# Reordering the per-pass body: TR_RING order, transposes of the next batch, split H groups, and the matching orders on the tensor, scalar, vector and pool engines

A Trainium2 kernel in raw Bass, reviewed for correctness before it was run.

## The reference

~~~python
import numpy as np
import jax
import jax.numpy as jnp
def _softmax(x, axis=-1):
    return jax.nn.softmax(x, axis=axis)
def _gelu(x):
    return jax.nn.gelu(x, approximate=True)
def _silu(x):
    return jax.nn.silu(x)
def _sigmoid(x):
    return jax.nn.sigmoid(x)
def _layernorm(x, axis=-1, eps=1e-05):
    m = jnp.mean(x, axis=axis, keepdims=True)
    v = jnp.var(x, axis=axis, keepdims=True)
    return (x - m) / jnp.sqrt(v + eps)
def _scatter_add(tgt, idx, src, axis=0):
    return tgt.at[idx].add(src)
def _segment_sum(src, seg, n):
    return jax.ops.segment_sum(src, seg, n)
kernel_name = 'mk_sandwich_d1_jaxref_r2_2f6a4d'
def setup_inputs(seed: int=0):
    np.random.seed(seed)
    _w = jnp.asarray
    def _L0_attn_setup():
        import jax, jax.numpy as jnp
        import numpy as np
        D_MODEL = 512
        D_STATE = 128
        key = jax.random.key(seed)
        ks = jax.random.split(key, 16)
        dm, ds = (D_MODEL, D_STATE)
        def lin(kw, kb, out_f, in_f):
            bound = 1.0 / np.sqrt(in_f)
            W = jax.random.uniform(kw, (out_f, in_f), jnp.float32, -bound, bound)
            b = jax.random.uniform(kb, (out_f,), jnp.float32, -bound, bound)
            return (W, b)
        x = jax.random.normal(ks[0], (8, 1024, dm), jnp.float32)
        A = jax.random.normal(ks[1], (ds, ds), jnp.float32) * 0.05
        B_w, B_b = lin(ks[2], ks[3], ds, dm)
        C_w, C_b = lin(ks[4], ks[5], dm, ds)
        D_w, D_b = lin(ks[6], ks[7], dm, dm)
        s_w1, s_b1 = lin(ks[8], ks[9], dm // 2, dm)
        s_w2, s_b2 = lin(ks[10], ks[11], ds, dm // 2)
        g_w, g_b = lin(ks[12], ks[13], dm, dm)
        return {'x': x, 'A': A, 'B_w': B_w, 'B_b': B_b, 'C_w': C_w, 'C_b': C_b, 'D_w': D_w, 'D_b': D_b, 's_w1': s_w1, 's_b1': s_b1, 's_w2': s_w2, 's_b2': s_b2, 'g_w': g_w, 'g_b': g_b}
    _L0_attn_in = _L0_attn_setup()
    def _L0_ffn_setup():
        import jax, jax.numpy as jnp
        import numpy as np
        D_MODEL = 512
        EXPERT_DIM = 256
        N_EXPERTS = 8
        TOP_K = 2
        def _sq_relu(h):
            return jnp.square(jax.nn.relu(h))
        key = jax.random.key(seed)
        ks = jax.random.split(key, 6)
        s = 0.02
        x = jax.random.normal(ks[0], (2, 1024, D_MODEL), dtype=jnp.float32)
        Ws1 = jax.random.normal(ks[1], (D_MODEL, EXPERT_DIM), dtype=jnp.float32) * s
        Ws2 = jax.random.normal(ks[2], (EXPERT_DIM, D_MODEL), dtype=jnp.float32) * s
        W1 = jax.random.normal(ks[3], (N_EXPERTS, D_MODEL, EXPERT_DIM), dtype=jnp.float32) * s
        W2 = jax.random.normal(ks[4], (N_EXPERTS, EXPERT_DIM, D_MODEL), dtype=jnp.float32) * s
        Wr = jax.random.normal(ks[5], (D_MODEL, N_EXPERTS), dtype=jnp.float32) * s
        return {'x': x, 'Ws1': Ws1, 'Ws2': Ws2, 'W1': W1, 'W2': W2, 'Wr': Wr}
    _L0_ffn_in = _L0_ffn_setup()
    _d = {'L0_attn_x': _L0_attn_in['x'], 'L0_attn_A': _L0_attn_in['A'], 'L0_attn_B_w': _L0_attn_in['B_w'], 'L0_attn_B_b': _L0_attn_in['B_b'], 'L0_attn_C_w': _L0_attn_in['C_w'], 'L0_attn_C_b': _L0_attn_in['C_b'], 'L0_attn_D_w': _L0_attn_in['D_w'], 'L0_attn_D_b': _L0_attn_in['D_b'], 'L0_attn_s_w1': _L0_attn_in['s_w1'], 'L0_attn_s_b1': _L0_attn_in['s_b1'], 'L0_attn_s_w2': _L0_attn_in['s_w2'], 'L0_attn_s_b2': _L0_attn_in['s_b2'], 'L0_attn_g_w': _L0_attn_in['g_w'], 'L0_attn_g_b': _L0_attn_in['g_b'], 'L0_ffn_Ws1': _L0_ffn_in['Ws1'], 'L0_ffn_Ws2': _L0_ffn_in['Ws2'], 'L0_ffn_W1': _L0_ffn_in['W1'], 'L0_ffn_W2': _L0_ffn_in['W2'], 'L0_ffn_Wr': _L0_ffn_in['Wr']}
    _x0 = _d['L0_attn_x']
    _d['L0_attn_x'] = jax.random.normal(jax.random.fold_in(jax.random.key(seed), 1), (8, 1024, 512), dtype=_x0.dtype)
    del _x0
    return _d
def reference(L0_attn_x, L0_attn_A, L0_attn_B_w, L0_attn_B_b, L0_attn_C_w, L0_attn_C_b, L0_attn_D_w, L0_attn_D_b, L0_attn_s_w1, L0_attn_s_b1, L0_attn_s_w2, L0_attn_s_b2, L0_attn_g_w, L0_attn_g_b, L0_ffn_Ws1, L0_ffn_Ws2, L0_ffn_W1, L0_ffn_W2, L0_ffn_Wr):
    def _L0_attn_ref(x, A, B_w, B_b, C_w, C_b, D_w, D_b, s_w1, s_b1, s_w2, s_b2, g_w, g_b):
        import jax, jax.numpy as jnp
        import numpy as np
        D_MODEL = 512
        D_STATE = 128
        s = jax.nn.sigmoid(jax.nn.silu(jnp.einsum('btd,hd->bth', x, s_w1) + s_b1) @ s_w2.T + s_b2)
        Bt = jnp.einsum('btd,sd->bts', x, B_w) + B_b
        u = Bt * s
        h0 = jnp.zeros((x.shape[0], A.shape[0]), x.dtype)
        def step(h, u_t):
            h = h @ A.T + u_t
            return (h, h)
        _, hs = jax.lax.scan(step, h0, jnp.swapaxes(u, 0, 1))
        hs = jnp.swapaxes(hs, 0, 1)
        y = jnp.einsum('bts,ds->btd', hs, C_w) + C_b + jnp.einsum('btd,ed->bte', x, D_w) + D_b
        gate = jax.nn.sigmoid(jnp.einsum('btd,ed->bte', x, g_w) + g_b)
        return y * gate
    def _L0_ffn_ref(x, Ws1, Ws2, W1, W2, Wr):
        import jax, jax.numpy as jnp
        import numpy as np
        D_MODEL = 512
        EXPERT_DIM = 256
        N_EXPERTS = 8
        TOP_K = 2
        def _sq_relu(h):
            return jnp.square(jax.nn.relu(h))
        shape = x.shape
        xf = x.reshape(-1, D_MODEL)
        out_shared = _sq_relu(xf @ Ws1) @ Ws2
        logits = xf @ Wr
        top_vals, top_idx = jax.lax.top_k(logits, TOP_K)
        rw = jax.nn.softmax(top_vals.astype(jnp.float32), axis=-1).astype(x.dtype)
        onehot = jax.nn.one_hot(top_idx, N_EXPERTS, dtype=x.dtype)
        prob = jnp.einsum('tk,tke->te', rw, onehot)
        prob = jnp.trunc(prob)
        h = _sq_relu(jnp.einsum('td,edf->tef', xf, W1))
        y = jnp.einsum('tef,efd->ted', h, W2)
        out_routed = jnp.einsum('ted,te->td', y, prob)
        return (out_shared + out_routed).reshape(shape)
    x = L0_attn_x
    x = x + _layernorm(_L0_attn_ref(_layernorm(x, axis=-1), L0_attn_A, L0_attn_B_w, L0_attn_B_b, L0_attn_C_w, L0_attn_C_b, L0_attn_D_w, L0_attn_D_b, L0_attn_s_w1, L0_attn_s_b1, L0_attn_s_w2, L0_attn_s_b2, L0_attn_g_w, L0_attn_g_b), axis=-1)
    x = x + _layernorm(_L0_ffn_ref(_layernorm(x, axis=-1), L0_ffn_Ws1, L0_ffn_Ws2, L0_ffn_W1, L0_ffn_W2, L0_ffn_Wr), axis=-1)
    return x
_drawn_inputs = setup_inputs
def setup_inputs(seed=0):
    import zlib
    import numpy as np
    out = dict(_drawn_inputs(seed))
    spreads = {}
    factors = {'L0_attn_B_b': 5.509, 'L0_attn_s_b1': 55.607, 'L0_attn_s_b2': 8.0, 'L0_attn_g_b': 6.637}
    for name, (base, spread) in spreads.items():
        noise = np.random.default_rng([zlib.crc32(name.encode()), seed]).standard_normal(out[name].shape)
        drawn = base * np.exp(spread * noise) if base else spread * noise
        out[name] = jnp.asarray(drawn.astype(out[name].dtype))
    for name, factor in factors.items():
        out[name] = (out[name] * factor).astype(out[name].dtype)
    return out
~~~

## The kernel before

This version passed the check below.

Parts that the change does not touch are left out, as marked.

~~~python
from contextlib import ExitStack
import concourse.bass as bass
from concourse import mybir
ALU = mybir.AluOpType
ACT = mybir.ActivationFunctionType
AX = mybir.AxisListType
F32 = mybir.dt.float32
F32R = mybir.dt.float32r
I32 = mybir.dt.int32
P = 128
EPS = 1e-5
def build(nc, x, A, AT, BwT, Bb, CwT, Cb, DwT, Db, s1T, s1b, s2T, s2b, gwT, gb, Ws1, Ws2, W1, W2, Wr, eye, out):
    NB, T, D = x.shape
    NS = A.shape[0]
    NE, _, FH = W1.shape
    KD = D // P
    KF = FH // P
    L = T // P
    MS = 4
    NM = L // MS
    assert NS == P and D == 512 and FH == 256 and L == 8 and T == P * L
    x_v = x.rearrange("b (c j) d -> b c j d", j=L)
    out_v = out.rearrange("b (c j) d -> b c j d", j=L)
    x1_dram = nc.dram_tensor("x1_scratch", [NB, T, D], F32).ap()
    x1_v = x1_dram.rearrange("b (c j) d -> b c j d", j=L)
    with ExitStack() as ctx:
        def sb(name, shape, dt=F32):
            return ctx.enter_context(nc.sbuf_tensor(name, shape, dt))
        def sem(name):
            return ctx.enter_context(nc.semaphore(name))
# ... lines 31 to 39 left out
        RC = 2 * NE
# ... lines 41 to 62 left out
        POW = [1, 2, 3, 4, 5, 6, 7, 8, 16, 24, 32, 64, 96, 128, 256, 384, 512]
# ... lines 64 to 84 left out
        TR = [ctx.enter_context(nc.psum_tensor(f"TR{i}", [P, 512], F32)) for i in range(2)]
        TM = [ctx.enter_context(nc.psum_tensor(f"TM{i}", [P, 512], F32)) for i in range(3)]
        FM = [ctx.enter_context(nc.psum_tensor(f"FM{i}", [P, 512], F32)) for i in range(2)]
        SC = ctx.enter_context(nc.psum_tensor("SC", [P, 512], F32))
        BODY = dict(g_done=L, scan_done=12, y_done=L, t_done=L, w1_done=NM * KF, r_done=NM, rt_done=NM, w2_done=L,
# ... lines 90 to 94 left out
        PREP = dict(ft_done=L, h_done=NM * KF, b_done=NM, s_done=NM,
# ... lines 96 to 98 left out
        S = {n: sem(n) for n in (*BODY, *PREP)}
# ... lines 100 to 112 left out
        EDGE = {n: sem("routed_" + n) for n in (
            "x_in", "o_ok", "o_st", "w_in0", "w_in1", "w_free", "ws_in", "var", "rs", "xn", "tr", "xt", "lg", "d", "e",
            "pr", "h", "hr", "hr1", "y", "acc")}
        def body_at(name, b, i=0):
            k = BODY[name]
            return b * k + (k if k == 16 else i + 1)
        def prep_at(name, n, i=0):
            k = PREP[name]
            return n * k + (k if k == 16 else i + 1)
# ... lines 122 to 134 left out
        PA = u_f[:, 384:512]
        PP = [sg[:, 0:128], sg[:, 128:256]]
        brow, grow = hf[:, 0, :], hf[:, 1, :]
        BIAS_ROWS = [(0, Cb, brow), (32, Cb, brow), (64, Db, brow), (96, Db, brow), (0, gb, grow), (32, gb, grow)]
        def kt(ap, n):
            return ap.rearrange("p (k n) -> p k n", n=n)
        R_hi = f2_hi[:, 0:KD * RC].rearrange("p (k c) -> p k c", c=RC)
        F2H = f2_hi[:, KD * RC:]
        SPLITS = [("s1", s1_w[0][:, :], s1_w[1][:, :]), ("b", b_w[0][:, :], b_w[1][:, :]),
                  ("s2", s2_w[0][:, :], s2_w[1][:, :]),
                  ("g", g_w[0][:, :], g_w[1][:, :]), ("d", d_w[0][:, :], d_w[1][:, :]),
                  ("c", c_w[0][:, :], c_w[1][:, :]),
                  ("f1", f1_w[0][:, :], f1_w[1][:, :]), ("f2", F2H, f2_lo[:, :])]
        GROUP = {"s1": 0, "b": 0, "s2": 0, "r": 0, "g": 1, "d": 2, "c": 3, "f1": 3, "f2": 3}
        LOADS = {0: 9, 1: 1, 2: 1, 3: 3}
        TM_RING = (3, ["g0", "g1", "z4", "z5", "g2", "z6", "z7", "g3", "y0", "g4", "y1", "g5", "y2", "g6", "y3", "g7",
                       "y4", "y5", "y6", "y7", "z0", "z1", "z2", "z3"])
        FM_RING = (2, ["w10", "w11", "r1", "h00", "h01", "b0", "s0", "w00", "w01", "r0", "h10", "h11", "b1", "s1"])
        TR_RING = (2, ["t0", "t1", "f0", "t2", "f1", "f2", "f3", "t3", "t4", "t5", "f4", "f5", "t6", "f6", "f7", "t7"])
        HF_RING = (2, ["w10", "w11", "r1", "h00", "h01", "w00", "w01", "r0", "h10", "h11"])
        for size, order in (TM_RING, FM_RING, TR_RING, HF_RING):
            assert len(order) % size == 0
        TAIL = {"w10", "w11", "r1", "z4", "z5", "z6", "z7"}
        PREPS = {"f", "h", "b", "s"}
        def shift(name):
            return -1 if name in TAIL else 1 if name[0] in PREPS else 0
        def slot(ring, name):
            size, order = ring
            return order.index(name) % size
        def before(ring, name, rep):
            size, order = ring
            i, back = order.index(name), 0
            while True:
                i -= size
# ... lines 169 to 174 left out
        def tm_bank(name):
            return TM[slot(TM_RING, name)]
        def fm_bank(name):
            return FM[slot(FM_RING, name)]
        def tr_bank(name):
# ... lines 180 to 191 left out
        TM_FREED = {"g": "gate_ok", "y": "v_ok", "z": "zn_ok"}
        FM_FREED = {"w": "relu_ok", "r": "lg_ok", "h": "h1_ok", "b": "u_ok", "s": "s_ok"}
        TR_FREED = {"t": "t_lo", "f": "ft_lo"}
        HF_FREED = {"w": "h2lo_ok", "r": "rt_done", "h": "h1lo_ok"}
        NT = NB * L
# ... lines 197 to 219 left out
        def _(eng):
            eng.dma_start(xin[:, :, :], x_v[0]).then_inc(S["xin_ld"], 16)
            eng.dma_start(kt(raw["s1"], FH), s1T.rearrange("(k p) n -> p k n", p=P)).then_inc(w_ld[0], 16)
            eng.dma_start(kt(raw["b"], NS), BwT.rearrange("(k p) n -> p k n", p=P)).then_inc(w_ld[0], 16)
            eng.dma_start(kt(raw["s2"], NS), s2T.rearrange("(k p) n -> p k n", p=P)).then_inc(w_ld[0], 16)
# ... lines 225 to 233 left out
            for row, src, dst in BIAS_ROWS:
                eng.dma_start(dst[row:row + 1, :], src[None, :]).then_inc(w_ld[4], 16)
            eng.dma_start(comb[0:NE, :], eye[0:NE, 0:NE]).then_inc(w_ld[4], 16)
            eng.dma_start(comb[NE:RC, :], eye[0:NE, 0:NE]).then_inc(w_ld[4], 16)
            eng.dma_start(kt(raw["d"], D), DwT.rearrange("(k p) n -> p k n", p=P)).then_inc(w_ld[2], 16)
            eng.dma_start(raw["c"], CwT).then_inc(w_ld[3], 16)
            eng.dma_start(kt(raw["f1"], FH), Ws1.rearrange("(k p) n -> p k n", p=P)).then_inc(w_ld[3], 16)
            eng.dma_start(kt(raw["f2"], D), Ws2.rearrange("(k p) n -> p k n", p=P)).then_inc(w_ld[3], 16)
            eng.wait_ge(setup_act, 8)
            eng.wait_ge(setup_dve, 8)
            def one_pass(b, rep):
                if rep + 1 < NB:
                    eng.wait_ge(S["ft_done"], prep_at("ft_done", b, L - 1))
                    eng.dma_start(xin[:, :, :], x_v[b + 1]).then_inc(S["xin_ld"], 16)
                for m in range(NM):
                    js = slice(m * MS, (m + 1) * MS)
                    if rep > 0:
                        if m == NM - 1:
                            eng.wait_ge(S["out_ok"], body_at("out_ok", b - 1, L - 1))
                            eng.dma_start(out_v[b - 1][:, js, :], work[:, js, :]).then_inc(S[f"out_st{m}"], 16)
                        eng.wait_ge(S["x1_st" + str(m)], body_at("x1_st" + str(m), b - 1))
                        if m < NM - 1:
# ... lines 256 to 293 left out
        def _(eng):
# ... lines 295 to 326 left out
            def scan_step(b, rep, i):
                if i == 0:
                    eng.wait_ge(S["u_ok"], prep_at("u_ok", b, NM - 1))
                    if rep > 0:
                        eng.wait_ge(S["top_ok"], body_at("top_ok", b - 1, 0))
# ... lines 332 to 375 left out
            def T(b, rep, j):
                wait_free(eng, TR_RING, f"t{j}", b, rep, TR_FREED)
                eng.wait_ge(S["xn2_ok"], body_at("xn2_ok", b, j))
                transposes(tr_bank(f"t{j}"), work[:, j, :]).then_inc(S["t_done"], 1)
            def FT(b, rep, j):
                wait_free(eng, TR_RING, f"f{j}", b, rep, TR_FREED)
                eng.wait_ge(S["xn_ok"], prep_at("xn_ok", b + 1, j))
                transposes(tr_bank(f"f{j}"), xin[:, j, :]).then_inc(S["ft_done"], 1)
            def W1f(b, rep, m, f):
                name = f"w{m}{f}"
                i = b + shift(name)
                if f == 0:
                    eng.wait_ge(S["t_hi"], body_at("t_hi", i, m * MS + MS - 1))
                    eng.wait_ge(S["t_lo"], body_at("t_lo", i, m * MS + MS - 1))
                wait_free(eng, FM_RING, name, b, rep, FM_FREED)
                for k in range(KD):
                    o = k * FH + f * P
# ... lines 393 to 395 left out
            def R(b, rep, m):
                wait_free(eng, FM_RING, f"r{m}", b, rep, FM_FREED)
                for k in range(KD):
                    w = f2_hi[:, k * RC:k * RC + P]
# ... lines 400 to 402 left out
            def RT(b, rep, m):
# ... lines 404 to 415 left out
                    r = eng.matmul(SC[:, s * NE:(s + 1) * NE], lg[:, s * P:(s + 1) * P], comb[:, :],
                                   start=True, stop=True)
                r.then_inc(S["rt_done"], 1)
            def W2(b, rep, j):
                m, s = divmod(j, MS)
                i = b + shift(f"z{j}")
                if s == 0:
                    eng.wait_ge(S["h2hi_ok"], body_at("h2hi_ok", i, KF * m + KF - 1))
                    eng.wait_ge(S["h2lo_ok"], body_at("h2lo_ok", i, KF * m + KF - 1))
                wait_free(eng, TM_RING, f"z{j}", b, rep, TM_FREED)
                for f in range(KF):
                    c = slice(s * P, (s + 1) * P)
                    r = mm3(tm_bank(f"z{j}")[:, :], (h2_hi[:, f, c], h2_lo[:, f, c]),
                            (F2H[:, f * D:(f + 1) * D], f2_lo[:, f * D:(f + 1) * D]), f == 0, f == KF - 1)
                r.then_inc(S["w2_done"], 1)
            def H(b, rep, m):
                eng.wait_ge(S["ft_hi"], prep_at("ft_hi", b + 1, m * MS + MS - 1))
                eng.wait_ge(S["ft_lo"], prep_at("ft_lo", b + 1, m * MS + MS - 1))
                js = slice(m * MS, (m + 1) * MS)
                for f in range(KF):
                    name = f"h{m}{f}"
                    wait_free(eng, FM_RING, name, b, rep, FM_FREED)
                    for k in range(KD):
                        o = k * FH + f * P
                        r = mm3(fm_bank(name)[:, :], [w[:, o:o + P] for w in s1_w],
                                (xT_hi[:, js, k, :], xT_lo[:, js, k, :]), k == 0, k == KD - 1)
                    r.then_inc(S["h_done"], 1)
            def B(b, rep, m):
                js = slice(m * MS, (m + 1) * MS)
                wait_free(eng, FM_RING, f"b{m}", b, rep, FM_FREED)
                for k in range(KD):
                    r = mm3(fm_bank(f"b{m}")[:, :], [w[:, k * NS:(k + 1) * NS] for w in b_w],
                            (xT_hi[:, js, k, :], xT_lo[:, js, k, :]), k == 0, k == KD - 1)
                r.then_inc(S["b_done"], 1)
            def SG(b, rep, m):
                wait_free(eng, FM_RING, f"s{m}", b, rep, FM_FREED)
                eng.wait_ge(S["h1hi_ok"], prep_at("h1hi_ok", b + 1, KF * m + KF - 1))
                eng.wait_ge(S["h1lo_ok"], prep_at("h1lo_ok", b + 1, KF * m + KF - 1))
                for f in range(KF):
                    r = mm3(fm_bank(f"s{m}")[:, :], [w[:, f * NS:(f + 1) * NS] for w in s2_w],
                            (h1_hi[:, f, :], h1_lo[:, f, :]), f == 0, f == KF - 1)
                r.then_inc(S["s_done"], 1)
# ... lines 458 to 478 left out
                    W2(*a, 6)
                scan_step(*a, 10)
                if tail:
                    W2(*a, 7)
                scan_step(*a, 11)
                G(*a, 3)
                if tail:
                    RT(*a, 1)
            def body(b, rep):
                a = (b, rep)
                prep = rep + 1 < NB
                Y(*a, 0)
                G(*a, 4)
                Y(*a, 1)
                G(*a, 5)
                Y(*a, 2)
                T(*a, 0)
                G(*a, 6)
                Y(*a, 3)
                T(*a, 1)
                G(*a, 7)
                if prep:
                    FT(*a, 0)
                Y(*a, 4)
                T(*a, 2)
                if prep:
                    FT(*a, 1)
                    FT(*a, 2)
                    FT(*a, 3)
                    H(*a, 0)
                T(*a, 3)
                Y(*a, 5)
                if prep:
                    B(*a, 0)
                    SG(*a, 0)
                W1f(*a, 0, 0)
                W1f(*a, 0, 1)
                R(*a, 0)
                Y(*a, 6)
                T(*a, 4)
                RT(*a, 0)
                Y(*a, 7)
                T(*a, 5)
                W2(*a, 0)
                W2(*a, 1)
                if prep:
                    FT(*a, 4)
                W2(*a, 2)
                W2(*a, 3)
                if prep:
                    FT(*a, 5)
                T(*a, 6)
                if prep:
                    FT(*a, 6)
                    FT(*a, 7)
                    H(*a, 1)
                T(*a, 7)
                if prep:
                    B(*a, 1)
                    SG(*a, 1)
            eng.wait_ge(setup_act, 9)
            eng.wait_ge(setup_dve, 11)
            for m in range(NM):
                for j in range(m * MS, (m + 1) * MS):
                    FT(-1, -1, j)
                H(-1, -1, m)
                B(-1, -1, m)
                SG(-1, -1, m)
            tail_and_scan(0, 0)
            body(0, 0)
            with eng.Fori(1, NB - 1) as b:
                tail_and_scan(b, 1)
                body(b, 1)
            tail_and_scan(NB - 1, NB - 1)
            body(NB - 1, NB - 1)
            for f in range(KF):
                W1f(NB, NB, 1, f)
            R(NB, NB, 1)
            for j in range(MS, L):
                W2(NB, NB, j)
            RT(NB, NB, 1)
# ... lines 560 to 587 left out
        def _(eng):
# ... lines 589 to 593 left out
            def gate(b, rep, j):
# ... lines 595 to 598 left out
                eng.activation(work[:, j, :], tm_bank(f"g{j}")[:, :], ACT.Sigmoid).then_inc(S["gate_ok"], 1)
            def hs(b, rep, j):
                if j < L - 1:
                    eng.wait_ge(S["scan_ok"], body_at("scan_ok", b, 5 + j))
# ... lines 603 to 605 left out
                eng.activation(hs_hi[:, j % 2, :], src, ACT.Copy).then_inc(S["hs_hi_ok"], 1)
            def t_hi(b, rep, j):
                eng.wait_ge(S["t_done"], body_at("t_done", b, j))
                if j == 0 and rep > 0:
# ... lines 610 to 612 left out
                eng.activation(x2T_hi[:, j % MS, :, :], tr_bank(f"t{j}")[:, :].rearrange("p (k n) -> p k n", n=P),
                               ACT.Copy).then_inc(S["t_hi"], 1)
            def ft_hi(b, rep, j):
                eng.wait_ge(S["ft_done"], prep_at("ft_done", b + 1, j))
                if rep >= 0:
                    eng.wait_ge(S["y_done"], body_at("y_done", b, j))
                eng.activation(xT_hi[:, j, :, :], tr_bank(f"f{j}")[:, :].rearrange("p (k n) -> p k n", n=P), ACT.Copy)\
                   .then_inc(S["ft_hi"], 1)
            def hidden(b, rep, m, f):
                name = f"w{m}{f}"
                i = b + shift(name)
                eng.wait_ge(S["w1_done"], body_at("w1_done", i, KF * m + f))
                wait_free(eng, HF_RING, name, b, rep, HF_FREED)
                eng.activation(hf_row(name), fm_bank(name)[:, :], ACT.Relu).then_inc(S["relu_ok"], 1)
                eng.wait_ge(S["relu_ok"], body_at("relu_ok", i, KF * m + f))
                eng.activation(hf_row(name), hf_row(name), ACT.Square).then_inc(S["sq_ok"], 1)
            def lg(b, rep, m):
                name = f"r{m}"
                eng.wait_ge(S["r_done"], body_at("r_done", b + shift(name), m))
                wait_free(eng, HF_RING, name, b, rep, HF_FREED)
                eng.activation(hf_row(name)[0:RC, :], fm_bank(name)[0:RC, :], ACT.Copy).then_inc(S["lg_ok"], 1)
            def sig(b, rep, m, f):
                name = f"h{m}{f}"
                eng.wait_ge(S["h_done"], prep_at("h_done", b + 1, KF * m + f))
                wait_free(eng, HF_RING, name, b, rep, HF_FREED)
                eng.activation(hf_row(name), fm_bank(name)[:, :], ACT.Sigmoid, bias=b_col[:, f:f + 1])\
                   .then_inc(S["sig_ok"], 1)
            def s_gate(b, rep, m):
                eng.wait_ge(S["s_done"], prep_at("s_done", b + 1, m))
                if m or rep >= 0:
                    eng.wait_ge(S["u_ok"], prep_at("u_ok", b + 1 if m else b, (m - 1) % NM))
                eng.activation(sg[:, :], fm_bank(f"s{m}")[:, :], ACT.Sigmoid, bias=b_col[:, 2:3])\
                   .then_inc(S["s_ok"], 1)
            def zn(b, rep, j):
                eng.wait_ge(S["z_nm"], body_at("z_nm", b + shift(f"z{j}"), j))
                eng.activation(work[:, j, :], tm_bank(f"z{j}")[:, :], ACT.Identity, bias=nmz[:, j:j + 1],
# ... lines 649 to 662 left out
                    zn(*a, 5)
                hs(*a, 0)
                hs(*a, 1)
                if tail:
                    zn(*a, 6)
                gate(*a, 3)
                if tail:
                    zn(*a, 7)
            def body(b, rep):
                a = (b, rep)
                prep = rep + 1 < NB
                hs(*a, 2)
                gate(*a, 4)
                hs(*a, 3)
                gate(*a, 5)
                hs(*a, 4)
                t_hi(*a, 0)
                gate(*a, 6)
                hs(*a, 5)
                t_hi(*a, 1)
                gate(*a, 7)
                if prep:
                    ft_hi(*a, 0)
                hs(*a, 6)
                t_hi(*a, 2)
                if prep:
                    ft_hi(*a, 1)
                    ft_hi(*a, 2)
                    ft_hi(*a, 3)
                    sig(*a, 0, 0)
                    sig(*a, 0, 1)
                t_hi(*a, 3)
                hs(*a, 7)
                if prep:
                    s_gate(*a, 0)
                hidden(*a, 0, 0)
                hidden(*a, 0, 1)
                lg(*a, 0)
                t_hi(*a, 4)
                t_hi(*a, 5)
                zn(*a, 0)
                zn(*a, 1)
                if prep:
                    ft_hi(*a, 4)
                zn(*a, 2)
                zn(*a, 3)
                if prep:
                    ft_hi(*a, 5)
                t_hi(*a, 6)
                if prep:
                    ft_hi(*a, 6)
                    ft_hi(*a, 7)
                    sig(*a, 1, 0)
                    sig(*a, 1, 1)
                t_hi(*a, 7)
                if prep:
                    s_gate(*a, 1)
            eng.wait_ge(setup_dve, 11)
            for m in range(NM):
                for j in range(m * MS, (m + 1) * MS):
                    ft_hi(-1, -1, j)
                for f in range(KF):
                    sig(-1, -1, m, f)
                s_gate(-1, -1, m)
            tail_and_scan(0, 0)
            body(0, 0)
            with eng.Fori(1, NB - 1) as b:
                tail_and_scan(b, 1)
                body(b, 1)
            tail_and_scan(NB - 1, NB - 1)
# ... lines 733 to 757 left out
        def _(eng):
# ... lines 759 to 765 left out
            def ln1_stats(n, j):
                if j == 0:
                    eng.wait_ge(S["xin_ld"], prep_at("xin_ld", n))
                stats(xin[:, j, :], 0, mv1[:, j, :])
                if j % MS == MS - 1:
                    m = j // MS
                    js = slice(m * MS, (m + 1) * MS)
                    eng.tensor_scalar(ve1[:, js], mv1[:, js, 1], EPS, None, ALU.add).then_inc(S["l1_var"], 1)
            def ln1_norm(n, j):
                eng.wait_ge(S["l1_rs"], prep_at("l1_rs", n, j // MS))
                eng.tensor_scalar(xin[:, j, :], xin[:, j, :], mv1[:, j, 0:1], rs1[:, j:j + 1],
                                  ALU.subtract, ALU.mult).then_inc(S["xn_ok"], 1)
            def scan_add(b, rep, i):
# ... lines 779 to 789 left out
                r.then_inc(S["scan_ok"], 1)
            def hs_low(b, rep, j):
                eng.wait_ge(S["hs_hi_ok"], body_at("hs_hi_ok", b, j))
                src = u[:, j, :] if j < L - 1 else carry[:, 1:P + 1]
                eng.tensor_tensor(hs_lo[:, j % 2, :], src, hs_hi[:, j % 2, :].bitcast(F32), ALU.subtract)\
                   .then_inc(S["hs_lo_ok"], 1)
            def attn(b, rep, j):
                eng.wait_ge(S["y_done"], body_at("y_done", b, j))
                eng.wait_ge(S["gate_ok"], body_at("gate_ok", b, j))
# ... lines 799 to 801 left out
                stats(work[:, j, :], 1, mvv[:, j, :])
                eng.tensor_scalar(rsv[:, j:j + 1], mvv[:, j, 1:2], EPS, None, ALU.add).then_inc(S["v_var"], 1)
            def attn_norm(b, rep, j):
                eng.wait_ge(S["v_rs"], body_at("v_rs", b, j))
                eng.tensor_scalar(work[:, j, :], work[:, j, :], mvv[:, j, 0:1], rsv[:, j:j + 1],
                                  ALU.subtract, ALU.mult).then_inc(S["vn_ok"], 1)
            def x1_stats(b, rep, j):
                eng.wait_ge(S["x1_ok"], body_at("x1_ok", b, j))
                stats(xres[:, j, :], 2, mvx[:, j, :])
                eng.tensor_scalar(rsx[:, j:j + 1], mvx[:, j, 1:2], EPS, None, ALU.add).then_inc(S["x1_var"], 1)
            def x1_norm(b, rep, j):
                eng.wait_ge(S["x1_rs"], body_at("x1_rs", b, j))
                eng.tensor_scalar(work[:, j, :], xres[:, j, :], mvx[:, j, 0:1], rsx[:, j:j + 1],
                                  ALU.subtract, ALU.mult).then_inc(S["xn2_ok"], 1)
            def low_of(dst, bank, hi):
                return eng.tensor_tensor(dst, bank[:, :].rearrange("p (k n) -> p k n", n=P), hi.bitcast(F32),
                                         ALU.subtract)
            def t_low(b, rep, j):
                eng.wait_ge(S["t_hi"], body_at("t_hi", b, j))
                low_of(x2T_lo[:, j % MS, :, :], tr_bank(f"t{j}"), x2T_hi[:, j % MS, :, :]).then_inc(S["t_lo"], 1)
# ... lines 822 to 824 left out
            def h1(b, rep, m, f):
# ... lines 826 to 831 left out
                if m or rep >= 0:
                    eng.wait_ge(S["s_done"], prep_at("s_done", b + 1 if m else b, (m - 1) % NM))
                eng.tensor_copy(h1_hi[:, f, :], h).then_inc(S["h1hi_ok"], 1)
            def u_of(b, rep, m):
                eng.wait_ge(S["s_ok"], prep_at("s_ok", b + 1, m))
                eng.wait_ge(S["b_done"], prep_at("b_done", b + 1, m))
                if rep >= 0:
                    eng.wait_ge(S["hs_hi_ok"], body_at("hs_hi_ok", b, min(m * MS + MS - 1, L - 2)))
                js = slice(m * MS, (m + 1) * MS)
                eng.scalar_tensor_tensor(out=u[:, js, :].rearrange("p a b -> p (a b)"), in0=fm_bank(f"b{m}")[:, :],
                                         scalar=b_col[:, 3:4], in1=sg[:, :], op0=ALU.add, op1=ALU.mult)\
                   .then_inc(S["u_ok"], 1)
            def h2(b, rep, m, f):
                name = f"w{m}{f}"
                i = b + shift(name)
# ... lines 847 to 851 left out
                eng.tensor_copy(h2_hi[:, f, :], hf_row(name)).then_inc(S["h2hi_ok"], 1)
            def top(b, rep, m):
                i = b + shift(f"r{m}")
                eng.wait_ge(S["rt_done"], body_at("rt_done", i, m))
# ... lines 856 to 860 left out
                link(eng.tensor_tensor(dif[:, bass.ds(i * L + m * MS, MS)], mx8[:, :, 1], mx8[:, :, 0], ALU.subtract))
            def z_stats(b, rep, j):
                i = b + shift(f"z{j}")
                eng.wait_ge(S["w2_done"], body_at("w2_done", i, j))
                stats(tm_bank(f"z{j}")[:, :], 3, mvz[:, j, :])
                eng.tensor_scalar(rsz[:, j:j + 1], mvz[:, j, 1:2], EPS, None, ALU.add).then_inc(S["z_var"], 1)
            def z_shift(b, rep, j):
                i = b + shift(f"z{j}")
                eng.wait_ge(S["z_rs"], body_at("z_rs", i, j))
                eng.scalar_tensor_tensor(out=nmz[:, j:j + 1], in0=mvz[:, j, 0:1], scalar=-1.0, in1=rsz[:, j:j + 1],
                                         op0=ALU.mult, op1=ALU.mult).then_inc(S["z_nm"], 1)
# ... lines 872 to 918 left out
                    z_shift(*a, 7)
                if prep:
                    ln1_stats(b + 1, 6)
                    ln1_stats(b + 1, 7)
                if tail:
                    top(*a, 1)
                if prep:
                    for j in range(MS):
                        ln1_norm(b + 1, j)
            def body(b, rep):
                a = (b, rep)
                prep = rep + 1 < NB
                attn(*a, 0)
                hs_low(*a, 2)
                attn_norm(*a, 0)
                if prep:
                    for j in range(MS, L):
                        ln1_norm(b + 1, j)
                for j in range(1, L):
                    attn(*a, j)
                    if j + 2 < L:
                        hs_low(*a, j + 2)
                    x1_stats(*a, j - 1)
                    attn_norm(*a, j)
                    x1_norm(*a, j - 1)
                    if j in (2, 3, 4):
                        t_low(*a, j - 2)
                    if j == 3 and prep:
                        ft_low(*a, 0)
                    if j == 4:
                        if prep:
                            ft_low(*a, 1)
                            ft_low(*a, 2)
                            ft_low(*a, 3)
                            h1(*a, 0, 0)
                            h1(*a, 0, 1)
                        t_low(*a, 3)
                    if j == 5:
                        if prep:
                            u_of(*a, 0)
                        h2(*a, 0, 0)
                        h2(*a, 0, 1)
                    if j == 6:
                        t_low(*a, 4)
                        top(*a, 0)
                    if j == 7:
                        t_low(*a, 5)
                z_stats(*a, 0)
                z_stats(*a, 1)
                x1_stats(*a, 7)
                z_shift(*a, 0)
                z_shift(*a, 1)
                x1_norm(*a, 7)
                if prep:
                    ft_low(*a, 4)
                z_stats(*a, 2)
                z_stats(*a, 3)
                z_shift(*a, 2)
                z_shift(*a, 3)
                if prep:
                    ft_low(*a, 5)
                t_low(*a, 6)
                if prep:
                    ft_low(*a, 6)
                    ft_low(*a, 7)
                    h1(*a, 1, 0)
                    h1(*a, 1, 1)
                t_low(*a, 7)
                if prep:
                    u_of(*a, 1)
            eng.memset(carry[:, 0:1], 0.0)
            for t in (ones2, bias_y, bias_g):
                r = eng.memset(t[:, :].bitcast(F32), 0.0)
            r.then_inc(setup_dve, 1)
            copied = [0]
            def copy_power(dst):
                copied[0] += 1
                eng.wait_ge(pw_mm, copied[0])
                eng.tensor_copy(dst, SC[:, 0:P]).then_inc(pw_cp, 1)
            idx = {k: i for i, k in enumerate(POW)}
            k = 1
            while k < POW[-1]:
                if 2 * k < POW[-1]:
# ... lines 1002 to 1054 left out
            eng.wait_ge(exp_ok, 1)
            eng.tensor_scalar(dif[:, :], dif[:, :], 1.0, None, ALU.add).then_inc(flag_dve, 1)
            eng.wait_ge(flag_dve, 1)
            eng.reciprocal(dif[:, :], dif[:, :]).then_inc(flag_dve, 1)
            eng.wait_ge(flag_dve, 2)
            eng.tensor_scalar(dif[:, :], dif[:, :], 1.0, None, ALU.is_ge).then_inc(flag_dve, 1)
            eng.wait_ge(flag_dve, 3)
            eng.tensor_reduce(flag[:, 0:1], dif[:, :], AX.X, ALU.max).then_inc(flag_dve, 1)
            eng.wait_ge(flag_pool, 1)
            eng.tensor_copy(flag_i[:, :], flag[:, 1:2]).then_inc(flag_ok, 1)
            def routed_norm(dst, src):
                link(eng.bn_stats(st6[:, 0, :], src))
                link(eng.bn_aggr(q_mv, st6[:, 0, :]))
                eng.tensor_scalar(q_rs, q_mv[:, 1:2], EPS, None, ALU.add).then_inc(EDGE["var"], 1)
                take(eng, "rs")
                return eng.tensor_scalar(dst, src, q_mv[:, 0:1], q_rs, ALU.subtract, ALU.mult)
# ... lines 1071 to 1095 left out
        def _(eng):
            eng.memset(negh[:, :], -0.5).then_inc(pchain, 1)
            eng.wait_ge(pchain, 1)
            def power(dst, src, n):
                return eng.tensor_tensor(dst, src, negh[:, 0:n], ALU.pow)
            def ln1_rs(n, m):
                eng.wait_ge(S["l1_var"], prep_at("l1_var", n, m))
                js = slice(m * MS, (m + 1) * MS)
                power(rs1[:, js], ve1[:, js], MS).then_inc(S["l1_rs"], 1)
            def v_rs(b, j):
                eng.wait_ge(S["v_var"], body_at("v_var", b, j))
                power(rsv[:, j:j + 1], rsv[:, j:j + 1], 1).then_inc(S["v_rs"], 1)
            def x1_rs(b, j):
                eng.wait_ge(S["x1_var"], body_at("x1_var", b, j))
                power(rsx[:, j:j + 1], rsx[:, j:j + 1], 1).then_inc(S["x1_rs"], 1)
            def z_rs(b, j):
                eng.wait_ge(S["z_var"], body_at("z_var", b, j))
                power(rsz[:, j:j + 1], rsz[:, j:j + 1], 1).then_inc(S["z_rs"], 1)
            def x1(b, j):
                if j % MS == 0:
# ... lines 1116 to 1118 left out
                eng.tensor_tensor(xres[:, j, :], work[:, j, :], xres[:, j, :], ALU.add).then_inc(S["x1_ok"], 1)
            def outs(b, j):
                eng.wait_ge(S["zn_ok"], body_at("zn_ok", b, j))
                eng.tensor_tensor(work[:, j, :], work[:, j, :], xres[:, j, :], ALU.add).then_inc(S["out_ok"], 1)
            def h1_low(n, m, f):
                name, i = f"h{m}{f}", KF * m + f
                eng.wait_ge(S["h1hi_ok"], prep_at("h1hi_ok", n, i))
                eng.tensor_tensor(h1_lo[:, f, :], hf_row(name), h1_hi[:, f, :].bitcast(F32),
                                  ALU.subtract).then_inc(S["h1lo_ok"], 1)
            def h2_low(b, m, f):
                name, i = f"w{m}{f}", KF * m + f
                eng.wait_ge(S["h2hi_ok"], body_at("h2hi_ok", b, i))
                eng.tensor_tensor(h2_lo[:, f, :], hf_row(name), h2_hi[:, f, :].bitcast(F32),
                                  ALU.subtract).then_inc(S["h2lo_ok"], 1)
            def tail(b, ln1):
                h2_low(b, 1, 0)
                h2_low(b, 1, 1)
                z_rs(b, 4)
                if ln1 is not None:
                    ln1_rs(ln1, 0)
                z_rs(b, 5)
                outs(b, 4)
                z_rs(b, 6)
                outs(b, 5)
                z_rs(b, 7)
                outs(b, 6)
                outs(b, 7)
                if ln1 is not None:
                    ln1_rs(ln1, 1)
            def body(b, rep):
                prep = rep + 1 < NB
                v_rs(b, 0)
                x1(b, 0)
                for j in range(1, L):
                    v_rs(b, j)
                    x1_rs(b, j - 1)
                    x1(b, j)
                    if j == 4 and prep:
                        h1_low(b + 1, 0, 0)
                        h1_low(b + 1, 0, 1)
                    if j == 5:
                        h2_low(b, 0, 0)
                        h2_low(b, 0, 1)
                z_rs(b, 0)
                z_rs(b, 1)
                x1_rs(b, 7)
                outs(b, 0)
                outs(b, 1)
                z_rs(b, 2)
                z_rs(b, 3)
                outs(b, 2)
                outs(b, 3)
                if prep:
                    h1_low(b + 1, 1, 0)
                    h1_low(b + 1, 1, 1)
            for m in range(NM):
                ln1_rs(0, m)
            for m in range(NM):
                for f in range(KF):
                    h1_low(0, m, f)
            for m in range(NM):
                ln1_rs(1, m)
            body(0, 0)
            with eng.Fori(1, NB - 1) as b:
                tail(b - 1, b + 1)
                body(b, 1)
            tail(NB - 2, None)
            body(NB - 1, NB - 1)
            tail(NB - 1, None)
            eng.wait_ge(flag_dve, 4)
            eng.partition_all_reduce(flag[:, 1:2], flag[:, 0:1], P, bass.bass_isa.ReduceOp.max).then_inc(flag_pool, 1)
# ... lines 1190 to 1193 left out
def kernel(**inputs):
# ... lines 1195 to 1202 left out
    def give(name, array):
        array = np.ascontiguousarray(array)
        arrays[name] = array
        args.append(nc.dram_tensor(name, array.shape, mybir.dt.from_np(array.dtype), kind="ExternalInput").ap())
# ... lines 1207 to 1212 left out
    out = nc.dram_tensor("out_0", a["x"].shape, F32, kind="ExternalOutput").ap()
# ... lines 1214 to 1217 left out
~~~

## The change

The body of each pass now spreads the transposes and the first hidden layer of the next batch more evenly between the present batch's output, router and expert matmuls. FT moves ahead of and between the Y and G groups, and H is issued one hidden half at a time so that a W2 group can run between the halves. TR_RING takes the new order of the transposes. The scalar, vector and pool bodies follow the same order so that no engine sits on work whose input arrives late.

~~~diff
--- before.py
+++ after.py
@@ -149,9 +149,9 @@
         LOADS = {0: 9, 1: 1, 2: 1, 3: 3}
         TM_RING = (3, ["g0", "g1", "z4", "z5", "g2", "z6", "z7", "g3", "y0", "g4", "y1", "g5", "y2", "g6", "y3", "g7",
                        "y4", "y5", "y6", "y7", "z0", "z1", "z2", "z3"])
         FM_RING = (2, ["w10", "w11", "r1", "h00", "h01", "b0", "s0", "w00", "w01", "r0", "h10", "h11", "b1", "s1"])
-        TR_RING = (2, ["t0", "t1", "f0", "t2", "f1", "f2", "f3", "t3", "t4", "t5", "f4", "f5", "t6", "f6", "f7", "t7"])
+        TR_RING = (2, ["f0", "t0", "f1", "t1", "f2", "f3", "t2", "t3", "f4", "f5", "t4", "t5", "f6", "f7", "t6", "t7"])
         HF_RING = (2, ["w10", "w11", "r1", "h00", "h01", "w00", "w01", "r0", "h10", "h11"])
         for size, order in (TM_RING, FM_RING, TR_RING, HF_RING):
             assert len(order) % size == 0
         TAIL = {"w10", "w11", "r1", "z4", "z5", "z6", "z7"}
@@ -427,20 +427,20 @@
                     c = slice(s * P, (s + 1) * P)
                     r = mm3(tm_bank(f"z{j}")[:, :], (h2_hi[:, f, c], h2_lo[:, f, c]),
                             (F2H[:, f * D:(f + 1) * D], f2_lo[:, f * D:(f + 1) * D]), f == 0, f == KF - 1)
                 r.then_inc(S["w2_done"], 1)
-            def H(b, rep, m):
-                eng.wait_ge(S["ft_hi"], prep_at("ft_hi", b + 1, m * MS + MS - 1))
-                eng.wait_ge(S["ft_lo"], prep_at("ft_lo", b + 1, m * MS + MS - 1))
+            def H(b, rep, m, f):
+                name = f"h{m}{f}"
+                if f == 0:
+                    eng.wait_ge(S["ft_hi"], prep_at("ft_hi", b + 1, m * MS + MS - 1))
+                    eng.wait_ge(S["ft_lo"], prep_at("ft_lo", b + 1, m * MS + MS - 1))
+                wait_free(eng, FM_RING, name, b, rep, FM_FREED)
                 js = slice(m * MS, (m + 1) * MS)
-                for f in range(KF):
-                    name = f"h{m}{f}"
-                    wait_free(eng, FM_RING, name, b, rep, FM_FREED)
-                    for k in range(KD):
-                        o = k * FH + f * P
-                        r = mm3(fm_bank(name)[:, :], [w[:, o:o + P] for w in s1_w],
-                                (xT_hi[:, js, k, :], xT_lo[:, js, k, :]), k == 0, k == KD - 1)
-                    r.then_inc(S["h_done"], 1)
+                for k in range(KD):
+                    o = k * FH + f * P
+                    r = mm3(fm_bank(name)[:, :], [w[:, o:o + P] for w in s1_w],
+                            (xT_hi[:, js, k, :], xT_lo[:, js, k, :]), k == 0, k == KD - 1)
+                r.then_inc(S["h_done"], 1)
             def B(b, rep, m):
                 js = slice(m * MS, (m + 1) * MS)
                 wait_free(eng, FM_RING, f"b{m}", b, rep, FM_FREED)
                 for k in range(KD):
@@ -490,49 +490,57 @@
                 Y(*a, 0)
                 G(*a, 4)
                 Y(*a, 1)
                 G(*a, 5)
+                if prep:
+                    FT(*a, 0)
                 Y(*a, 2)
                 T(*a, 0)
                 G(*a, 6)
+                if prep:
+                    FT(*a, 1)
                 Y(*a, 3)
                 T(*a, 1)
                 G(*a, 7)
                 if prep:
-                    FT(*a, 0)
+                    FT(*a, 2)
                 Y(*a, 4)
+                if prep:
+                    FT(*a, 3)
+                Y(*a, 5)
                 T(*a, 2)
                 if prep:
-                    FT(*a, 1)
-                    FT(*a, 2)
-                    FT(*a, 3)
-                    H(*a, 0)
+                    H(*a, 0, 0)
+                    H(*a, 0, 1)
                 T(*a, 3)
-                Y(*a, 5)
                 if prep:
                     B(*a, 0)
                     SG(*a, 0)
+                Y(*a, 6)
+                if prep:
+                    FT(*a, 4)
                 W1f(*a, 0, 0)
                 W1f(*a, 0, 1)
                 R(*a, 0)
-                Y(*a, 6)
+                if prep:
+                    FT(*a, 5)
+                Y(*a, 7)
                 T(*a, 4)
                 RT(*a, 0)
-                Y(*a, 7)
+                W2(*a, 0)
                 T(*a, 5)
-                W2(*a, 0)
+                if prep:
+                    FT(*a, 6)
                 W2(*a, 1)
                 if prep:
-                    FT(*a, 4)
+                    FT(*a, 7)
                 W2(*a, 2)
+                T(*a, 6)
+                if prep:
+                    H(*a, 1, 0)
                 W2(*a, 3)
                 if prep:
-                    FT(*a, 5)
-                T(*a, 6)
-                if prep:
-                    FT(*a, 6)
-                    FT(*a, 7)
-                    H(*a, 1)
+                    H(*a, 1, 1)
                 T(*a, 7)
                 if prep:
                     B(*a, 1)
                     SG(*a, 1)
@@ -540,9 +548,10 @@
             eng.wait_ge(setup_dve, 11)
             for m in range(NM):
                 for j in range(m * MS, (m + 1) * MS):
                     FT(-1, -1, j)
-                H(-1, -1, m)
+                for f in range(KF):
+                    H(-1, -1, m, f)
                 B(-1, -1, m)
                 SG(-1, -1, m)
             tail_and_scan(0, 0)
             body(0, 0)
@@ -674,47 +683,50 @@
                 hs(*a, 2)
                 gate(*a, 4)
                 hs(*a, 3)
                 gate(*a, 5)
+                if prep:
+                    ft_hi(*a, 0)
                 hs(*a, 4)
                 t_hi(*a, 0)
                 gate(*a, 6)
+                if prep:
+                    ft_hi(*a, 1)
                 hs(*a, 5)
                 t_hi(*a, 1)
                 gate(*a, 7)
                 if prep:
-                    ft_hi(*a, 0)
+                    ft_hi(*a, 2)
                 hs(*a, 6)
+                if prep:
+                    ft_hi(*a, 3)
+                hs(*a, 7)
                 t_hi(*a, 2)
                 if prep:
-                    ft_hi(*a, 1)
-                    ft_hi(*a, 2)
-                    ft_hi(*a, 3)
                     sig(*a, 0, 0)
                     sig(*a, 0, 1)
                 t_hi(*a, 3)
-                hs(*a, 7)
                 if prep:
                     s_gate(*a, 0)
+                    ft_hi(*a, 4)
                 hidden(*a, 0, 0)
                 hidden(*a, 0, 1)
                 lg(*a, 0)
+                if prep:
+                    ft_hi(*a, 5)
                 t_hi(*a, 4)
                 t_hi(*a, 5)
+                if prep:
+                    ft_hi(*a, 6)
+                    ft_hi(*a, 7)
                 zn(*a, 0)
                 zn(*a, 1)
-                if prep:
-                    ft_hi(*a, 4)
+                t_hi(*a, 6)
                 zn(*a, 2)
-                zn(*a, 3)
-                if prep:
-                    ft_hi(*a, 5)
-                t_hi(*a, 6)
-                if prep:
-                    ft_hi(*a, 6)
-                    ft_hi(*a, 7)
+                if prep:
                     sig(*a, 1, 0)
                     sig(*a, 1, 1)
+                zn(*a, 3)
                 t_hi(*a, 7)
                 if prep:
                     s_gate(*a, 1)
             eng.wait_ge(setup_dve, 11)
@@ -930,60 +942,91 @@
                 prep = rep + 1 < NB
                 attn(*a, 0)
                 hs_low(*a, 2)
                 attn_norm(*a, 0)
-                if prep:
-                    for j in range(MS, L):
-                        ln1_norm(b + 1, j)
-                for j in range(1, L):
-                    attn(*a, j)
-                    if j + 2 < L:
-                        hs_low(*a, j + 2)
-                    x1_stats(*a, j - 1)
-                    attn_norm(*a, j)
-                    x1_norm(*a, j - 1)
-                    if j in (2, 3, 4):
-                        t_low(*a, j - 2)
-                    if j == 3 and prep:
-                        ft_low(*a, 0)
-                    if j == 4:
-                        if prep:
-                            ft_low(*a, 1)
-                            ft_low(*a, 2)
-                            ft_low(*a, 3)
-                            h1(*a, 0, 0)
-                            h1(*a, 0, 1)
-                        t_low(*a, 3)
-                    if j == 5:
-                        if prep:
-                            u_of(*a, 0)
-                        h2(*a, 0, 0)
-                        h2(*a, 0, 1)
-                    if j == 6:
-                        t_low(*a, 4)
-                        top(*a, 0)
-                    if j == 7:
-                        t_low(*a, 5)
+                attn(*a, 1)
+                hs_low(*a, 3)
+                x1_stats(*a, 0)
+                attn_norm(*a, 1)
+                x1_norm(*a, 0)
+                if prep:
+                    ft_low(*a, 0)
+                attn(*a, 2)
+                hs_low(*a, 4)
+                x1_stats(*a, 1)
+                attn_norm(*a, 2)
+                x1_norm(*a, 1)
+                t_low(*a, 0)
+                if prep:
+                    ln1_norm(b + 1, 4)
+                    ft_low(*a, 1)
+                attn(*a, 3)
+                hs_low(*a, 5)
+                x1_stats(*a, 2)
+                attn_norm(*a, 3)
+                x1_norm(*a, 2)
+                t_low(*a, 1)
+                if prep:
+                    ln1_norm(b + 1, 5)
+                    ft_low(*a, 2)
+                attn(*a, 4)
+                hs_low(*a, 6)
+                if prep:
+                    ft_low(*a, 3)
+                x1_stats(*a, 3)
+                attn_norm(*a, 4)
+                x1_norm(*a, 3)
+                if prep:
+                    ln1_norm(b + 1, 6)
+                attn(*a, 5)
+                hs_low(*a, 7)
+                t_low(*a, 2)
+                x1_stats(*a, 4)
+                attn_norm(*a, 5)
+                x1_norm(*a, 4)
+                if prep:
+                    ln1_norm(b + 1, 7)
+                    h1(*a, 0, 0)
+                    h1(*a, 0, 1)
+                t_low(*a, 3)
+                if prep:
+                    u_of(*a, 0)
+                attn(*a, 6)
+                x1_stats(*a, 5)
+                attn_norm(*a, 6)
+                x1_norm(*a, 5)
+                if prep:
+                    ft_low(*a, 4)
+                h2(*a, 0, 0)
+                h2(*a, 0, 1)
+                if prep:
+                    ft_low(*a, 5)
+                attn(*a, 7)
+                x1_stats(*a, 6)
+                attn_norm(*a, 7)
+                x1_norm(*a, 6)
+                t_low(*a, 4)
+                top(*a, 0)
                 z_stats(*a, 0)
+                t_low(*a, 5)
+                x1_stats(*a, 7)
+                if prep:
+                    ft_low(*a, 6)
                 z_stats(*a, 1)
-                x1_stats(*a, 7)
                 z_shift(*a, 0)
+                x1_norm(*a, 7)
                 z_shift(*a, 1)
-                x1_norm(*a, 7)
-                if prep:
-                    ft_low(*a, 4)
+                if prep:
+                    ft_low(*a, 7)
                 z_stats(*a, 2)
+                t_low(*a, 6)
+                z_shift(*a, 2)
+                if prep:
+                    h1(*a, 1, 0)
                 z_stats(*a, 3)
-                z_shift(*a, 2)
+                if prep:
+                    h1(*a, 1, 1)
                 z_shift(*a, 3)
-                if prep:
-                    ft_low(*a, 5)
-                t_low(*a, 6)
-                if prep:
-                    ft_low(*a, 6)
-                    ft_low(*a, 7)
-                    h1(*a, 1, 0)
-                    h1(*a, 1, 1)
                 t_low(*a, 7)
                 if prep:
                     u_of(*a, 1)
             eng.memset(carry[:, 0:1], 0.0)
@@ -1133,13 +1176,13 @@
             def tail(b, ln1):
                 h2_low(b, 1, 0)
                 h2_low(b, 1, 1)
                 z_rs(b, 4)
-                if ln1 is not None:
-                    ln1_rs(ln1, 0)
                 z_rs(b, 5)
                 outs(b, 4)
                 z_rs(b, 6)
+                if ln1 is not None:
+                    ln1_rs(ln1, 0)
                 outs(b, 5)
                 z_rs(b, 7)
                 outs(b, 6)
                 outs(b, 7)
@@ -1152,26 +1195,27 @@
                 for j in range(1, L):
                     v_rs(b, j)
                     x1_rs(b, j - 1)
                     x1(b, j)
-                    if j == 4 and prep:
+                    if j == 5 and prep:
                         h1_low(b + 1, 0, 0)
                         h1_low(b + 1, 0, 1)
-                    if j == 5:
+                    if j == 6:
                         h2_low(b, 0, 0)
                         h2_low(b, 0, 1)
                 z_rs(b, 0)
+                x1_rs(b, 7)
                 z_rs(b, 1)
-                x1_rs(b, 7)
                 outs(b, 0)
+                z_rs(b, 2)
                 outs(b, 1)
-                z_rs(b, 2)
+                outs(b, 2)
+                if prep:
+                    h1_low(b + 1, 1, 0)
                 z_rs(b, 3)
-                outs(b, 2)
+                if prep:
+                    h1_low(b + 1, 1, 1)
                 outs(b, 3)
-                if prep:
-                    h1_low(b + 1, 1, 0)
-                    h1_low(b + 1, 1, 1)
             for m in range(NM):
                 ln1_rs(0, m)
             for m in range(NM):
                 for f in range(KF):
~~~

## The check

The check is the build for the chip, then a run in the instruction-level simulator with its race detector on. The run must end, and the outputs must be finite and agree with the reference within bounds. The ways it can end:

A. it passes
B. a data race: two accesses to the same memory (SBUF, PSUM or DRAM) that nothing orders, a PSUM bank conflict among them
C. a semaphore race: a wait that different increments can meet, or an increment or clear that is not ordered with a wait and can change what the wait sees
D. deadlock or hang: instructions wait on each other for ever, whether the build finds the cycle, the simulator stops, or the run times out
E. NaN or inf turns up in an output or on the way
F. wrong values: finite, but they differ from the reference by more than the check allows
G. a read of memory that was never written or still holds another tile's data, or an access out of bounds
H. the build refuses the kernel: no space, an operand or instruction that the hardware rules do not allow, or a check of the builder such as low-precision accumulation
I. the chip stops the program with an error

## The review, before the run

**TR banks.** The new PE body issues FT0 T0 FT1 T1 FT2 FT3 T2 T3 FT4 FT5 T4 T5 FT6 FT7 T6 T7, which is the new `TR_RING` element for element. ACT's `ft_hi`/`t_hi` and DVE's `ft_low`/`t_low` keep that order too. Bank 0 holds f0 f1 f2 t2 f4 t4 f6 t6, and bank 1 holds t0 t1 f3 t3 f5 t5 f7 t7. Each writer waits for `t_lo` or `ft_lo` of the previous holder, and that DVE read itself waits for the ACT read. The PSUM page forbids two engines in one bank and quadrant; the chain keeps them apart.

- f0 is now the ring head, so its previous holder is t6 of the pass before (f6 of the prologue when `rep` is 0).
- Prologue: f1 waits for f0, f2 for f1, f4 for f2, f5 for f3.
- Last pass, without f: t1→t0, t2→old t6, t3→t1, t4→t2, t5→t3, t6→t4, t7→t5.

**Other rings.** FM stays H00 H01 B0 SG0 W00 W01 R0 H10 H11 B1 SG1. `W2(*a, 3)` between the H halves uses TM. HF and TM orders are unchanged. `H` waits for `ft_hi`/`ft_lo` only at `f == 0`, which is enough on one in-order queue. All callers pass `f`, and `h_done` still counts 00, 01, 10, 11.

**Reuse of xT.** `ft_hi` waits `body_at("y_done", b, j)`. G(j) is issued before Y(j) for every j, and the TensorE page has matmuls complete in program order, so both readers are finished. `ft_low` inherits this through `ft_hi`.

**x2T.** t_hi4 follows `lg(*a, 0)`, which waits `r_done`, so W1f and R of the first half have finished reading.

**xin.** `ln1_norm` 4 to 7 are spread out but still in order, so the `xn_ok` counts hold. The next load waits for the eighth `ft_done`.

**u.** `u_of(*a, 0)` still follows hs_low 0 to 3 and waits `hs_hi_ok`.

**Deadlock, first half.**
- FT1 needs ft_lo0. DVE reaches it after x1_norm0 and needs only FT0 from PE.
- FT3 needs t_lo1, hence attn3, hence Y3; Y3 precedes FT3.
- T2 needs ft_lo2, hence FT2; FT2 is earlier.
- hs7 needs `y_done` 5. Y5 now precedes T2, and its bank needs only v_ok 3.
- SG0 needs Pool's `h1_low`, now at j == 5. Pool gets there after vn_ok 5; DVE's h1 pair precedes attn6.

**Deadlock, second half.**
- lg0's HF slot needs h2lo of w00. Pool does it at j == 6 after x1(6), which needs attn_norm6. DVE does that before ft_low4 and h2. Only then does it wait in ft_low5, behind ACT's lg0.
- T5 needs ft_lo5; DVE reaches it before attn7 without T5.
- FT6 needs t_lo4, then FT7 needs t_lo5; both depend only on earlier PE work.
- W2(3) reuses z0's bank: zn0 needs z_shift0, and DVE runs that after z_stats1, fed by W2(1).
- Pool ends with z_rs2, outs1, outs2, h1_low10, z_rs3, h1_low11, outs3. outs2 needs z_shift2, which DVE issues before h1_10; z_stats3 needs W2(3), before H11. No cycle closes.

**Pool tail.** `ln1_rs(ln1, 0)` moves behind z_rs6. DVE consumes this first-half `l1_rs` only at the end of its tail, and its fourth ln1_stats already had to precede z_shift5 in the old order.

**Last pass.** The same walk without prep closes.

**Semaphores and numerics.** Each touched semaphore keeps one producer engine and the same index order. Arithmetic, shapes and dtypes do not change.

**Least trust.** The unseen part of `before` deserves it: f0 now crosses the pass boundary, as t0 and t1 did in the old order. Those old cases already exercised absent names and both count formulas.

Chances: A 0.88, B 0.04, C 0.01, D 0.04, E 0.005, F 0.01, G 0.005, H 0.005, I 0.005.

Forecast: A

## The result

The version passed the check.

## An earlier try

An earlier version of this change deadlocked:

~~~text
DeadlockException: Deadlock detected!
simulate(): machine quiescent with 9 timeline(s) still parked — deadlock:
  core 0 I-2584: parked on SemWait { wait: SyncWait { sync_type: semaphore, id: 125, ant_name: Some("z_nm"), wait_mode: sem_ge_imm, wait_value: Some(4), wait_reg: None }, receive_overhead_ns: 8 }
  core 0 I-2586: parked on DeviceAcquire { device: Engine { engine: Activation, component: WAIT_STAGE }, role: OTHER, parts: DeviceParts { mask: 65535, mode: 0 } }
  core 0 I-3637: parked on SemWait { wait: SyncWait { sync_type: semaphore, id: 144, ant_name: Some("sig_ok"), wait_mode: sem_ge_imm, wait_value: Some(8), wait_reg: None }, receive_overhead_ns: 7 }
  core 0 I-3639: parked on DeviceAcquire { device: Engine { engine: DVE, component: WAIT_STAGE }, role: OTHER, parts: DeviceParts { mask: 65535, mode: 0 } }
  core 0 I-4867: parked on SemWait { wait: SyncWait { sync_type: semaphore, id: 150, ant_name: Some("h1hi_ok"), wait_mode: sem_ge_imm, wait_value: Some(8), wait_reg: None }, receive_overhead_ns: 35 }
  core 0 I-4869: parked on DeviceAcquire { device: Engine { engine: Pool, component: WAIT_STAGE }, role: OTHER, parts: DeviceParts { mask: 65535, mode: 0 } }
[cut]
~~~

From that version to this one:

~~~diff
--- before.py
+++ after.py
@@ -718,21 +718,20 @@
                 if prep:
                     ft_hi(*a, 6)
                     ft_hi(*a, 7)
                 zn(*a, 0)
                 zn(*a, 1)
                 t_hi(*a, 6)
                 zn(*a, 2)
                 if prep:
                     sig(*a, 1, 0)
+                    sig(*a, 1, 1)
                 zn(*a, 3)
-                if prep:
-                    sig(*a, 1, 1)
                 t_hi(*a, 7)
                 if prep:
                     s_gate(*a, 1)
             eng.wait_ge(setup_dve, 11)
             for m in range(NM):
                 for j in range(m * MS, (m + 1) * MS):
                     ft_hi(-1, -1, j)
                 for f in range(KF):
                     sig(-1, -1, m, f)
~~~

## Why

The change reorders four in-order instruction streams that wait on one another. For it to pass, each bank of a ring must still have one order on every engine, and no wait may stand ahead of the work that leads to its increment.

**The evening of `sig(1,1)` and `zn(3)`.** The earlier try decides this one. It differs from the passing version only in the scalar body, where it had `zn(3)` before `sig(1,1)`.
- Vector order in both versions: `h1(*a, 1, 0)`, `z_stats(*a, 3)`, `h1(*a, 1, 1)`, `z_shift(*a, 3)`.
- Scalar order in the earlier try: `sig(*a, 1, 0)`, `zn(*a, 3)`, `sig(*a, 1, 1)`.
- `zn(3)` waits on `z_nm` from `z_shift(3)`, which stands behind `h1(1,1)`. `h1(1,1)` needs `sig_ok` from `sig(1,1)`, which stands behind `zn(3)`. Neither can move.

The tool text fits. `z_nm` waits for 4, which `body_at` gives for j = 3 in pass 0. The `sig_ok` wait for 8 is the fourth `sig` of pass 0 after four in the prologue. Pool's `h1hi_ok` wait for 8 is the eighth `h1`. In Pool's order `z_rs(b, 3)` stands before `h1_low(b + 1, 1, 1)`, so Pool is a bystander.

In the passing version `sig(1,1)` precedes `zn(3)`. It needs H(1,1), whose PE predecessors include `W2(*a, 3)`. W2(3) takes z0's bank and its own wait is for `zn_ok` of z0; `zn(*a, 0)` stands ahead of both `sig` calls on ACT.

**Pool's moved pieces.**
- On DVE, the `h1(*a, 0, ·)` pair stands after `x1_norm(*a, 4)`, which waits for `x1_rs` 4, issued by Pool at j = 5. Left at j = 4, `h1_low` would stand ahead of that `x1_rs`, and each would wait for the other (not run).
- At j = 6, `h1_low` would stand behind `v_rs(b, 6)`. That needs `attn(*a, 6)`, behind `u_of(*a, 0)`, which needs SG0, which needs `h1lo_ok`. That also closes a cycle (not run). So j = 5 is the only fitting trip.
- The first-half `h2` pair stands after `attn_norm(*a, 6)`, which needs `v_rs` 6. `h2_low` therefore had to leave j = 5 for j = 6.

**ACT's `lg` and DVE's `ft_low(5)`.** `lg(*a, 0)` needs the HF slot of w00, freed by `h2lo_ok`. `ft_hi(5)` follows `lg` on ACT. On DVE the `h2` pair precedes `ft_low(*a, 5)`, so the slot is freed. With `ft_low(5)` ahead of `h2`, the two would wait on each other (not run).

**Transpose banks.** `TR_RING` matches the issue order on PE, and ACT and DVE read each bank in that order. Each writer waits for `t_lo` or `ft_lo` of the previous holder. A body changed without the list would wait on the wrong holder (not run).

**xT reuse.** FT now runs early, but `ft_hi` waits `body_at("y_done", b, j)`, and G(j) precedes Y(j) on PE. By the Trainium skill's TensorE page, matmuls complete in program order, so both readers have finished.

**H split.** Calls stay in the order 00, 01, 10, 11, so `h_done` counts and `FM_RING` are unchanged.

The run ended with the race detector on and values within bounds. It does not settle whether the new order is faster. The `h1` wait lines and part of `before` are left out above. Nor does one passing run prove each ordering argument here on its own.

## On a chip

The pass shows no deadlock or race under the simulator's timing; the waits quoted from the code do not depend on speed, so they should order a chip run the same way. Whether the early transposes really fill idle PE time is shown by nothing here. The PSUM page says two engines in one bank and quadrant at the same time raise `PSUM_COLLISION`, so the TR, TM and FM hand-overs are the places to watch on a chip.

## The review in hindsight

The forecast was right. It rested in part on matching the PE order to the new `TR_RING` element by element, and on walking Pool's moved `h1_low` and `h2_low` against DVE's order; both hold in the earlier try too.

There is a real flaw. The second-half walk ends with "z_stats3 needs W2(3), before H11. No cycle closes." It places ACT's `lg0` and `zn0`, but never places ACT's `sig(*a, 1, 1)` against `zn(*a, 3)`. All of that paragraph but its last sentence is equally true of the earlier try, which deadlocked on exactly that pair. The check that tells the two versions apart is one comparison: DVE has `h1(1,1)` before `z_shift(3)`, so ACT must have `sig(1,1)` before `zn(3)`, and the printed code has it so.

"Least trust" went to `before` and the pass boundary of f0. The fragile place was the new interleaving of H halves with W2 groups at the end of the body.

## What to carry to other kernels

When instructions of two chains are interleaved on several in-order engines, compare each pair of engines that feed each other in both directions: if one engine has the consumer of chain A before the producer of chain B, the other must have the producer of A before the consumer of B. A cycle can also run through three engines or more, so pairs alone are not enough. Moving one call on one engine can make the old place of a call on another engine a deadlock, so redo the walk for every engine, the scalar one included. When a bank ring is kept as a list, the list and the issue order have to change together.
